# A change to a kernel

A Trainium2 kernel in raw Bass. Each change is traced through the code before it is run; then its result is given, and at the end why.

## The inputs

From the reference program:

~~~python
kernel_name = 'mk_sandwich_d1_jaxref_r2_a8ec8b'
~~~

The reference program's inputs, by name, type and shape:

~~~text
L0_attn_x: float32 [8, 2048, 512]
L0_attn_Wq: float32 [512, 512]
L0_attn_bq: float32 [512]
L0_attn_Wk: float32 [512, 512]
L0_attn_bk: float32 [512]
L0_attn_Wv: float32 [512, 512]
L0_attn_bv: float32 [512]
L0_attn_Wo: float32 [512, 512]
L0_attn_bo: float32 [512]
L0_ffn_attn_mask: bool [2048, 2048]
L0_ffn_Wg: float32 [512, 16]
L0_ffn_Wq: float32 [16, 512, 64]
L0_ffn_bq: float32 [16, 64]
L0_ffn_Wkv: float32 [16, 512, 128]
L0_ffn_bkv: float32 [16, 128]
L0_ffn_Wo: float32 [16, 64, 512]
L0_ffn_bo: float32 [512]
L0_ffn_ln_g: float32 [512]
L0_ffn_ln_b: float32 [512]
~~~

## The kernel

This version passes the check below. Lines that stand in the diff are not repeated here, as marked.

~~~python
from contextlib import ExitStack
import concourse.bass as bass
from concourse import mybir
F32 = mybir.dt.float32
F32R = mybir.dt.float32r
ALU = mybir.AluOpType
ACT = mybir.ActivationFunctionType
AX = mybir.AxisListType
P = 128
B, S, E = 8, 2048, 512
H = 16
D = E // H
EC = E // P
NT = B * S // P
NV = NT // 2
EPS = 1e-5
SCALE = 1.0 / float(D) ** 0.5
OFF = -float(2 ** 100)
DMA = 16
def fused(nc, xa, xr, wq, wk, wv, wo, wq0, wk0, wv0, bo, ln_g, ln_b, v_d, out):
    with ExitStack() as ctx:
        def sb(name, shape, dt=F32):
            return ctx.enter_context(nc.sbuf_tensor(name, shape, dt))
        def sem(name):
            return ctx.enter_context(nc.semaphore(name))
        def bank(name):
            return ctx.enter_context(nc.psum_tensor(name, [P, E], F32))
        wk_hi, wk_lo = sb("wk_hi", [P, EC, E], F32R), sb("wk_lo", [P, EC, E], F32R)
# ... lines 29 to 37 stand in the diff
        g_row = sb("g_row", [P, E])
        b_row = sb("b_row", [P, E])
        minus_half = sb("minus_half", [P, 2])
        x_in = [sb(f"x_in{i}", [P, 2, E]) for i in range(2)]
        xn = [sb(f"xn{i}", [P, E]) for i in range(2)]
        xT_hi = [sb(f"xT_hi{i}", [P, EC, P], F32R) for i in range(2)]
# ... lines 44 to 51 stand in the diff
        pT = [sb(f"pT{i}", [P, 16, 32]) for i in range(2)]
        top = sb("top", [P, 16, 2])
        total = sb("total", [P, 16, 2])
# ... lines 55 to 82 stand in the diff
        aggr_done = {k: sem(f"aggr_done{k}") for k in "XABC"}
        var_done = {k: sem(f"var_done{k}") for k in "XABC"}
        root_done = {k: sem(f"root_done{k}") for k in "XABC"}
        minus_done = {k: sem(f"minus_done{k}") for k in "XABC"}
        shift_done = {k: sem(f"shift_done{k}") for k in "XABC"}
        xn_done = sem("xn_done")
        t_ready = sem("t_ready")
        xhi_done = sem("xhi_done")
        xlo_done = sem("xlo_done")
        k_ready = sem("k_ready")
        q_ready = sem("q_ready")
        v_ready = sem("v_ready")
        s_ready = sem("s_ready")
        o_ready = sem("o_ready")
        y_ready = sem("y_ready")
        kT_done = sem("kT_done")
        qT_done = sem("qT_done")
        vtok_done = sem("vtok_done")
        v_stored = [sem(f"v_stored{i}") for i in range(2)]
        v_moved = [sem(f"v_moved{i}") for i in range(2)]
        k_moved = [sem(f"k_moved{i}") for i in range(2)]
        p_moved = [sem(f"p_moved{i}") for i in range(2)]
        top_done = sem("top_done")
        sub_done = sem("sub_done")
        exp_done = sem("exp_done")
        total_done = sem("total_done")
        inv_done = sem("inv_done")
        norm_done = sem("norm_done")
        pT_done = sem("pT_done")
        ohi_done = sem("ohi_done")
        olo_done = sem("olo_done")
        lny_done = sem("lny_done")
        x1_done = sem("x1_done")
        lnx_done = sem("lnx_done")
        zg_done = sem("zg_done")
        z_done = sem("z_done")
# ... lines 119 to 126 stand in the diff
        def pair(v):
            return 0 <= v < NV
        block = ctx.enter_context(nc.Block())
        @block.sync
        def _(sp):
# ... lines 132 to 158 stand in the diff
                    if t >= 2:
                        sp.wait_ge(o_ready, t - 1)
                    sp.dma_start(v_key[t % 2][:, :, :],
                                 v_d[t % 2].rearrange("(r w) (h d) -> (w h) r d", w=8, d=D)).then_inc(v_moved[t % 2], DMA)
                t = s
                if tile(t):
                    sp.wait_ge(kT_done, t + 1)
# ... lines 166 to 175 stand in the diff
                    sp.wait_ge(pT_done, t + 1)
# ... lines 177 to 186 stand in the diff
                    if 2 <= v < NV:
                        sp.wait_ge(xn_done, 2 * (v - 1))
                        load_x(v)
                else:
                    v = (s - 2) // 2
                    if 2 <= v < NV:
                        sp.wait_ge(x1_done, 2 * (v - 1))
                        load_r(v)
                t = s
                if tile(t):
                    sp.wait_ge(vtok_done, t + 1)
                    if t >= 2:
                        sp.wait_ge(v_moved[t % 2], DMA * (t // 2))
                    sp.dma_start(v_d[t % 2], v_tok[t % 2][:, :]).then_inc(v_stored[t % 2], DMA)
            for i in range(2):
                sp.wait_ge(stored[i], NV // 2 * DMA)
        @block.gpsimd
        def _(pool):
            def root(k, v):
                pool.wait_ge(var_done[k], v + 1)
                nc.gpsimd.tensor_tensor(rs[k][:, v % 2, :], ve[k][:, :], minus_half[:, :], ALU.pow).then_inc(root_done[k], 1)
            for k in "kqv":
                nc.gpsimd.memset(w_0[k][0:1, 0, :], 0.0)
# ... lines 210 to 234 stand in the diff
                    root("A", v)
                t = s - 1
                if tile(t):
                    pool.wait_ge(inv_done, t + 1)
                    nc.gpsimd.tensor_tensor(probs[t % 2][:, :, :, :].rearrange("p i u k -> p (i u) k"),
                                            probs[t % 2][:, :, :, :].rearrange("p i u k -> p (i u) k"),
                                            inv[t % 2][:, :, :].rearrange("p i u -> p (i u)").unsqueeze(2).to_broadcast([P, 32, H]),
                                            ALU.mult).then_inc(norm_done, 1)
                v = (s - 4) // 2
                if s % 2 == 0 and pair(v):
# ... lines 245 to 251 stand in the diff
                    root("B", v)
                    for j in range(2):
                        pool.wait_ge(zg_done, 2 * v + j + 1)
                        nc.gpsimd.tensor_tensor(z[:, j, :], z[:, j, :], b_row[:, :], ALU.add).then_inc(z_done, 1)
                v = (s - 6) // 2
                if s % 2 == 0 and pair(v):
# ... lines 258 to 264 stand in the diff
                    if v >= 2:
                        pool.wait_ge(xn_done, 2 * (v - 1))
                    root("X", v)
        @block.vector
        def _(dve):
            def moments(k, v, scale=1.0, eps=EPS):
                dve.wait_ge(stats_done[k], 2 * (v + 1))
                if v:
                    dve.wait_ge(minus_done[k], v)
                for j in range(2):
                    nc.vector.bn_aggr(mv[k][:, j, :], st[k][:, j, :]).then_inc(aggr_done[k], 1)
                dve.wait_ge(aggr_done[k], 2 * (v + 1))
                if v:
                    dve.wait_ge(root_done[k], v)
                if scale == 1.0:
                    nc.vector.tensor_scalar(ve[k][:, :], mv[k][:, :, 1], eps, None, ALU.add).then_inc(var_done[k], 1)
                else:
# ... lines 282 to 288 stand in the diff
            def even_out(n, k):
                dve.wait_ge(w_loaded[k], 3 * DMA)
                nc.vector.tensor_tensor(raw[k][:, 0, :], raw[k][:, 0, :], w_0[k][:, 0, :], ALU.subtract).then_inc(w_even, 1)
                nc.vector.tensor_tensor(raw[k][:, 1:EC, :], raw[k][:, 1:EC, :],
# ... lines 293 to 353 stand in the diff
                    nc.vector.tensor_reduce(total[:, :, :].rearrange("p i u -> p (i u)"),
                                            probs[t % 2][:, :, :, :].rearrange("p i u k -> p (i u) k"), AX.X, ALU.add
                                            ).then_inc(total_done, 1)
                    dve.wait_ge(total_done, 2 * t + 1)
                    nc.vector.reciprocal(total[:, :, :], total[:, :, :]).then_inc(total_done, 1)
# ... lines 359 to 371 stand in the diff
                    if t >= 2:
                        dve.wait_ge(p_moved[t % 2], 4 * DMA * (t // 2))
                    nc.vector.transpose(pT[t % 2][:, :, :], probs[t % 2][:, :, :, :].rearrange("p i u k -> p i (u k)")
                                        ).then_inc(pT_done, 1)
                v = (s + 4) // 2
                if s % 2 == 0 and 1 <= v < NV:
                    x_moments(v)
                t = s
                if tile(t):
                    dve.wait_ge(q_ready, t + 1)
                    if t >= 2:
                        dve.wait_ge(s_ready, t - 1)
                    nc.vector.transpose(qT[t % 2][:, :, :].rearrange("p n h -> p h n"),
                                        ps_q[:, :].rearrange("p (h d) -> p h d", d=D)).then_inc(qT_done, 1)
                v = (s - 5) // 2
                if s % 2 == 1 and pair(v):
                    for j in range(2):
                        dve.wait_ge(lnx_done, 2 * v + j + 1)
                        nc.vector.tensor_tensor(z[:, j, :], z[:, j, :], g_row[:, :], ALU.mult).then_inc(zg_done, 1)
        @block.scalar
        def _(act):
            def shift(k, v):
                act.wait_ge(aggr_done[k], 2 * (v + 1))
                nc.scalar.activation(nm[k][:, :], mv[k][:, :, 0], ACT.Copy, scale=-1.0).then_inc(minus_done[k], 1)
                act.wait_ge(minus_done[k], v + 1)
                act.wait_ge(root_done[k], v + 1)
                for j in range(2):
                    nc.scalar.activation(sh[k][:, v % 2, j:j + 1], nm[k][:, j:j + 1], ACT.Identity,
                                         scale=rs[k][:, v % 2, j:j + 1]).then_inc(shift_done[k], 1)
            def scaled(dst, src, k, v, j):
                act.wait_ge(shift_done[k], 2 * (v + 1))
                return nc.scalar.activation(dst, src, ACT.Identity, bias=sh[k][:, v % 2, j:j + 1], scale=rs[k][:, v % 2, j:j + 1])
            def normalise(t):
# ... lines 405 to 430 stand in the diff
                    act.wait_ge(sub_done, t + 1)
                    nc.scalar.activation(probs[t % 2][:, :, :, :], probs[t % 2][:, :, :, :], ACT.Exp, scale=SCALE
                                         ).then_inc(exp_done, 1)
                t = s + 2
                if 2 <= t < NT:
                    normalise(t)
# ... lines 437 to 464 stand in the diff
        @block.tensor
        def _(pe):
            def transposes(t):
                pe.wait_ge(xn_done, t + 1)
                if t:
                    pe.wait_ge(xlo_done, t)
                for c in range(EC):
                    mm = nc.tensor.transpose(ps_t[:, c * P:(c + 1) * P], xn[t % 2][:, c * P:(c + 1) * P], ident[:, :])
                mm.then_inc(t_ready, 1)
            def project(t, ps, w_hi, w_lo, ready):
                x_hi, x_lo = xT_hi[t % 2], xT_lo[t % 2]
                for x, w in ((x_hi, w_hi), (x_lo, w_hi), (x_hi, w_lo)):
                    for e in range(EC):
# ... lines 478 to 484 stand in the diff
                    transposes(t)
                t = s - 1
                if tile(t):
                    pe.wait_ge(qT_done, t + 1)
                    pe.wait_ge(k_moved[t % 2], 4 * DMA * (t // 2 + 1))
                    if t:
                        pe.wait_ge(sub_done, t)
# ... lines 492 to 501 stand in the diff
                    pe.wait_ge(v_moved[t % 2], DMA * (t // 2 + 1))
                    pe.wait_ge(p_moved[t % 2], 4 * DMA * (t // 2 + 1))
                    if t:
# ... lines 505 to 547 stand in the diff
    v_d = nc.dram_tensor("v_d", (2, P, E), F32, kind="Internal").ap()
    fused(nc, xa, xr, wq, wk, wv, wo, wq0, wk0, wv0, bo, ln_g, ln_b, v_d, out)
def kernel(**inputs):
    import numpy as np
    from concourse import bacc
    from concourse.bass_utils import run_bass_kernel_spmd
    x = np.asarray(inputs["L0_attn_x"])
    laid = {"xa": x.reshape(B, 8, 2, 4, 2, 4, 4, E).transpose(0, 1, 5, 6, 3, 4, 2, 7).reshape(NV, P, 2, E),
            "xr": x.reshape(B, H, 8, 2, 4, 2, E).transpose(0, 2, 4, 5, 1, 3, 6).reshape(NV, P, 2, E)}
    for n in "qkv":
        w = np.asarray(inputs[f"L0_attn_W{n}"]).T
        laid[f"w{n}0"] = w[0]
        laid[f"w{n}"] = np.concatenate([np.asarray(inputs[f"L0_attn_b{n}"])[None], w[1:]]).reshape(EC, P, E).transpose(1, 0, 2)
    laid["wo"] = np.asarray(inputs["L0_attn_Wo"]).T.reshape(4, EC, D, E).transpose(0, 2, 1, 3).reshape(P, EC, E)
    laid["bo"] = inputs["L0_attn_bo"]
    laid["ln_g"], laid["ln_b"] = inputs["L0_ffn_ln_g"], inputs["L0_ffn_ln_b"]
    order = ["xa", "xr", "wq", "wk", "wv", "wo", "wq0", "wk0", "wv0", "bo", "ln_g", "ln_b"]
    arrays = {f"in_{n}": np.ascontiguousarray(laid[n]) for n in order}
    nc = bacc.Bacc("TRN2", target_bir_lowering=False, num_devices=1)
    args = [nc.dram_tensor(n, a.shape, mybir.dt.from_np(a.dtype), kind="ExternalInput").ap()
            for n, a in arrays.items()]
    out = nc.dram_tensor("out_0", (NV, P, 2, E), F32, kind="ExternalOutput").ap()
    build(nc, *args, out)
    got = run_bass_kernel_spmd(nc, [arrays], core_ids=[0])
    y = got.results[0]["out_0"].reshape(B, 8, 4, 2, H, 2, E)
    return np.ascontiguousarray(y.transpose(0, 4, 1, 5, 2, 3, 6)).reshape(B, S, E)
~~~

## The check

Each version is built for the chip and then run in the instruction-level simulator with its race detector on. The run must end, and the outputs must be finite and agree with the reference within bounds. A version can fail by a data race, a semaphore race, a deadlock, NaN or inf, wrong values, a read of memory that it has not written, or a refusal by the build. The simulator fills memory that was never written with NaN and refuses most reads of bytes that still belong to an earlier tile.

## Change 1, to the kernel above

~~~diff
--- before.py
+++ after.py
@@ -29,9 +29,7 @@
         wq_hi, wq_lo = sb("wq_hi", [P, EC, E], F32R), sb("wq_lo", [P, EC, E], F32R)
         wv_hi, wv_lo = sb("wv_hi", [P, EC, E], F32R), sb("wv_lo", [P, EC, E], F32R)
         wo_hi, wo_lo = sb("wo_hi", [P, EC, E], F32R), sb("wo_lo", [P, EC, E], F32R)
-        bo_raw = sb("bo_raw", [2 * D, E])
-        bo_split = sb("bo_split", [P, E], F32R)
-        ones = sb("ones", [P, P], F32R)
+        bo_row = sb("bo_row", [P, E])
         ident = sb("ident", [P, P])
         block_of = sb("block_of", [P, 4, 2])
         own = sb("own", [P, 2])
@@ -44,8 +42,8 @@
         xT_lo = [sb(f"xT_lo{i}", [P, EC, P], F32R) for i in range(2)]
         kT = [sb(f"kT{i}", [P, 32, H]) for i in range(2)]
         qT = [sb(f"qT{i}", [P, 32, H]) for i in range(2)]
-        k_bd = [sb(f"k_bd{i}", [P, 4, E]) for i in range(2)]
-        p_bd = [sb(f"p_bd{i}", [P, 4, E]) for i in range(2)]
+        k_bd = sb("k_bd", [P, 2, 2, E])
+        p_bd = sb("p_bd", [P, 2, 2, E])
         v_tok = [sb(f"v_tok{i}", [P, E]) for i in range(2)]
         v_key = [sb(f"v_key{i}", [P, 16, D]) for i in range(2)]
         probs = [sb(f"probs{i}", [P, 16, 2, H]) for i in range(2)]
@@ -55,28 +53,30 @@
         inv = [sb(f"inv{i}", [P, 16, 2]) for i in range(2)]
         oT_hi = [sb(f"oT_hi{i}", [P, EC, P], F32R) for i in range(2)]
         oT_lo = [sb(f"oT_lo{i}", [P, EC, P], F32R) for i in range(2)]
-        res = [sb(f"res{i}", [P, 2, E]) for i in range(2)]
-        x1 = [sb(f"x1_{i}", [P, 2, E]) for i in range(2)]
+        res = sb("res", [P, 2, 2, E])
+        x1 = sb("x1", [P, 3, 2, E])
         z = sb("z", [P, 2, E])
-        o_sb = [sb(f"o_sb{i}", [P, 2, E]) for i in range(2)]
+        o_sb = sb("o_sb", [P, 2, 2, E])
         st = {k: sb(f"st{k}", [P, 2, 6]) for k in "XABC"}
         mv = {k: sb(f"mv{k}", [P, 2, 2]) for k in "XABC"}
         ve = {k: sb(f"ve{k}", [P, 2]) for k in "XABC"}
         rs = {k: sb(f"rs{k}", [P, 2, 2]) for k in "XABC"}
         nm = {k: sb(f"nm{k}", [P, 2]) for k in "XABC"}
         sh = {k: sb(f"sh{k}", [P, 2, 2]) for k in "XABC"}
-        ps_t, ps_k, ps_q, ps_v = bank("ps_t"), bank("ps_k"), bank("ps_q"), bank("ps_v")
-        ps_s, ps_o = bank("ps_s"), bank("ps_o")
-        ps_y = [bank(f"ps_y{i}") for i in range(2)]
+        ps_t, ps_kv, ps_q, ps_y = bank("ps_t"), bank("ps_kv"), bank("ps_q"), bank("ps_y")
+        ps_s = ctx.enter_context(nc.psum_tensor("ps_s", [P, 2, E], F32))
+        ps_o = ctx.enter_context(nc.psum_tensor("ps_o", [P, 2, E], F32))
         w_loaded = {k: sem(f"w{k}_loaded") for k in "kqvo"}
         w0_loaded = sem("w0_loaded")
         w_even = sem("w_even")
         w_cast = sem("w_cast")
         w_split = sem("w_split")
-        bd_zeroed = sem("bd_zeroed")
+        k_zeroed = sem("k_zeroed")
+        p_zeroed = sem("p_zeroed")
         b_loaded = sem("b_loaded")
         consts = sem("consts")
-        bo_done = sem("bo_done")
+        own_done = sem("own_done")
+        y_done = sem("y_done")
         x_loaded = [sem(f"x_loaded{i}") for i in range(2)]
         r_loaded = [sem(f"r_loaded{i}") for i in range(2)]
         stats_done = {k: sem(f"stats_done{k}") for k in "XABC"}
@@ -119,8 +119,9 @@
         lnz_done = sem("lnz_done")
         out_done = sem("out_done")
         stored = [sem(f"stored{i}") for i in range(2)]
-        raw = {"k": k_bd[0], "q": k_bd[1], "v": p_bd[0], "o": p_bd[1]}
-        w_0 = {"k": z, "q": o_sb[0], "v": o_sb[1]}
+        raw = {"k": x1[:, 0:2, :, :].rearrange("p a b e -> p (a b) e"), "q": res[:, :, :, :].rearrange("p a b e -> p (a b) e"),
+               "v": o_sb[:, :, :, :].rearrange("p a b e -> p (a b) e"), "o": k_bd[:, :, :, :].rearrange("p a b e -> p (a b) e")}
+        w_0 = {"k": z[:, :, :], "q": p_bd[:, 0, :, :], "v": p_bd[:, 1, :, :]}
         slots = range(-4, NT + 8)
         def tile(t):
             return 0 <= t < NT
@@ -132,27 +133,28 @@
             def load_x(v):
                 sp.dma_start(x_in[v % 2][:, :, :], xa[v]).then_inc(x_loaded[v % 2], DMA)
             def load_r(v):
-                sp.dma_start(res[v % 2][:, :, :], xr[v]).then_inc(r_loaded[v % 2], DMA)
-            load_x(0)
+                sp.dma_start(res[:, v % 2, :, :], xr[v]).then_inc(r_loaded[v % 2], DMA)
+            for j in range(2):
+                sp.dma_start(x_in[0][:, j, :], xa[0][:, j, :]).then_inc(x_loaded[0], DMA)
             sp.wait_ge(consts, 1)
             for k, w, w0 in (("k", wk, wk0), ("q", wq, wq0), ("v", wv, wv0)):
-                sp.dma_start(raw[k][:, :, :], w).then_inc(w_loaded[k], DMA)
+                sp.dma_start(raw[k], w).then_inc(w_loaded[k], DMA)
                 row = w0.rearrange("(a f) -> a f", a=1)
                 sp.dma_start(w_0[k][1:P, 0, :], row.broadcast_to([P - 1, E])).then_inc(w_loaded[k], DMA)
                 sp.dma_start(w_0[k][:, 1, :], row.broadcast_to([P, E])).then_inc(w_loaded[k], DMA)
-            sp.dma_start(raw["o"][:, :, :], wo).then_inc(w_loaded["o"], DMA)
             load_x(1)
-            for row in (0, D):
-                sp.dma_start(bo_raw[row:row + 1, :], bo.rearrange("(a f) -> a f", a=1)).then_inc(b_loaded, DMA)
+            sp.dma_start(raw["o"], wo).then_inc(w_loaded["o"], DMA)
+            sp.dma_start(bo_row[:, :], bo.rearrange("(a f) -> a f", a=1).broadcast_to([P, E])).then_inc(b_loaded, DMA)
             sp.dma_start(g_row[:, :], ln_g.rearrange("(a f) -> a f", a=1).broadcast_to([P, E])).then_inc(b_loaded, DMA)
             sp.dma_start(b_row[:, :], ln_b.rearrange("(a f) -> a f", a=1).broadcast_to([P, E])).then_inc(b_loaded, DMA)
+            sp.wait_ge(w_split, 2)
             load_r(0)
             load_r(1)
             for s in slots:
                 v = (s - 7) // 2
                 if s % 2 == 1 and pair(v):
                     sp.wait_ge(out_done, 2 * (v + 1))
-                    sp.dma_start(out[v], o_sb[v % 2][:, :, :]).then_inc(stored[v % 2], DMA)
+                    sp.dma_start(out[v], o_sb[:, v % 2, :, :]).then_inc(stored[v % 2], DMA)
                 t = s - 1
                 if tile(t):
                     sp.wait_ge(v_stored[t % 2], DMA * (t // 2 + 1))
@@ -166,10 +168,10 @@
                     if t >= 2:
                         sp.wait_ge(s_ready, t - 1)
                     else:
-                        sp.wait_ge(bd_zeroed, t + 1)
+                        sp.wait_ge(k_zeroed, 1)
                     for g in range(4):
                         rows = slice(32 * g, 32 * g + 32)
-                        sp.dma_start(k_bd[t % 2][rows, g, :], kT[t % 2][rows, :, :].rearrange("p n h -> p (n h)")
+                        sp.dma_start(k_bd[rows, t % 2, g % 2, :], kT[t % 2][rows, :, :].rearrange("p n h -> p (n h)")
                                      ).then_inc(k_moved[t % 2], DMA)
                 t = s - 1
                 if tile(t):
@@ -177,10 +179,10 @@
                     if t >= 2:
                         sp.wait_ge(o_ready, t - 1)
                     else:
-                        sp.wait_ge(bd_zeroed, t + 3)
+                        sp.wait_ge(p_zeroed, 1)
                     for c in range(4):
                         rows = slice(32 * c, 32 * c + 32)
-                        sp.dma_start(p_bd[t % 2][rows, c, :], pT[t % 2][rows, :, :].rearrange("p n h -> p (n h)")
+                        sp.dma_start(p_bd[rows, t % 2, c % 2, :], pT[t % 2][rows, :, :].rearrange("p n h -> p (n h)")
                                      ).then_inc(p_moved[t % 2], DMA)
                 if s % 2 == 1:
                     v = (s + 1) // 2 + 2
@@ -210,25 +212,24 @@
             nc.gpsimd.drain().then_inc(consts, 1)
             nc.gpsimd.memset(minus_half[:, :], -0.5).then_inc(consts, 1)
             nc.gpsimd.memset(ident[:, :], 0.0).then_inc(consts, 1)
-            nc.gpsimd.memset(ones[:, :].bitcast(F32), 1.0).then_inc(consts, 1)
-            nc.gpsimd.memset(bo_split[:, :].bitcast(F32), 0.0).then_inc(consts, 1)
             nc.gpsimd.memset(block_of[:, :, :], 1.0).then_inc(consts, 1)
             for i in range(2):
                 nc.gpsimd.memset(xn[i][:, 0:1], 1.0).then_inc(consts, 1)
-            pool.wait_ge(consts, 8)
+            pool.wait_ge(consts, 6)
             nc.gpsimd.affine_select(out=ident[:, :], in_=ident[:, :], compare_op=ALU.not_equal, fill=1.0,
                                     base=0, pattern=[[-1, P]], channel_multiplier=1).then_inc(consts, 1)
-            pool.wait_ge(consts, 9)
+            pool.wait_ge(consts, 7)
             nc.gpsimd.affine_select(out=block_of[:, :, :], in_=block_of[:, :, :], compare_op=ALU.is_ge, fill=0.0,
                                     base=0, pattern=[[-32, 4], [-H, 2]], channel_multiplier=1).then_inc(consts, 1)
-            pool.wait_ge(consts, 10)
+            pool.wait_ge(consts, 8)
             nc.gpsimd.affine_select(out=block_of[:, :, :], in_=block_of[:, :, :], compare_op=ALU.is_ge, fill=0.0,
                                     base=H - 1, pattern=[[32, 4], [H, 2]], channel_multiplier=-1).then_inc(consts, 1)
             root("X", 0)
-            for i, buf in enumerate((k_bd[0], k_bd[1], p_bd[0], p_bd[1])):
-                pool.wait_ge(w_split, i + 1)
-                nc.gpsimd.memset(buf[:, :, :], 0.0).then_inc(bd_zeroed, 1)
-            pool.wait_ge(b_loaded, 4 * DMA)
+            pool.wait_ge(w_even, 6)
+            nc.gpsimd.memset(p_bd[:, :, :, :], 0.0).then_inc(p_zeroed, 1)
+            pool.wait_ge(w_split, 4)
+            nc.gpsimd.memset(k_bd[:, :, :, :], 0.0).then_inc(k_zeroed, 1)
+            pool.wait_ge(b_loaded, 3 * DMA)
             for s in slots:
                 v = (s - 4) // 2
                 if s % 2 == 0 and pair(v):
@@ -245,7 +246,7 @@
                     pool.wait_ge(r_loaded[v % 2], DMA * (v // 2 + 1))
                     for j in range(2):
                         pool.wait_ge(lny_done, 2 * v + j + 1)
-                        nc.gpsimd.tensor_tensor(x1[v % 2][:, j, :], x1[v % 2][:, j, :], res[v % 2][:, j, :], ALU.add
+                        nc.gpsimd.tensor_tensor(x1[:, v % 3, j, :], x1[:, v % 3, j, :], res[:, v % 2, j, :], ALU.add
                                                 ).then_inc(x1_done, 1)
                 v = (s - 5) // 2
                 if s % 2 == 1 and pair(v):
@@ -258,7 +259,7 @@
                     root("C", v)
                     for j in range(2):
                         pool.wait_ge(lnz_done, 2 * v + j + 1)
-                        nc.gpsimd.tensor_tensor(o_sb[v % 2][:, j, :], o_sb[v % 2][:, j, :], x1[v % 2][:, j, :], ALU.add
+                        nc.gpsimd.tensor_tensor(o_sb[:, v % 2, j, :], o_sb[:, v % 2, j, :], x1[:, v % 3, j, :], ALU.add
                                                 ).then_inc(out_done, 1)
                 v = (s + 4) // 2
                 if s % 2 == 0 and 1 <= v < NV:
@@ -282,7 +283,7 @@
                     nc.vector.tensor_scalar(ve[k][:, :], mv[k][:, :, 1], scale, eps, ALU.mult, ALU.add
                                             ).then_inc(var_done[k], 1)
             def x_moments(v):
-                dve.wait_ge(x_loaded[v % 2], DMA * (v // 2 + 1))
+                dve.wait_ge(x_loaded[v % 2], DMA * (v // 2 + 1 + (v % 2 == 0)))
                 for j in range(2):
                     nc.vector.bn_stats(st["X"][:, j, :], x_in[v % 2][:, j, :]).then_inc(stats_done["X"], 1)
                 moments("X", v)
@@ -293,61 +294,72 @@
                                         w_0[k][:, 1, :].unsqueeze(1).to_broadcast([P, EC - 1, E]), ALU.subtract).then_inc(w_even, 1)
             def low(n, k, hi, lo):
                 dve.wait_ge(w_cast, n + 1)
-                nc.vector.tensor_tensor(lo[:, :, :], raw[k][:, :, :], hi[:, :, :].bitcast(F32), ALU.subtract).then_inc(w_split, 1)
+                nc.vector.tensor_tensor(lo[:, :, :], raw[k], hi[:, :, :].bitcast(F32), ALU.subtract).then_inc(w_split, 1)
+            def x_low(t):
+                dve.wait_ge(xhi_done, t + 1)
+                nc.vector.tensor_tensor(xT_lo[t % 2][:, :, :], ps_t[:, :].rearrange("p (c n) -> p c n", n=P),
+                                        xT_hi[t % 2][:, :, :].bitcast(F32), ALU.subtract).then_inc(xlo_done, 1)
             x_moments(0)
             even_out(0, "k")
             even_out(1, "q")
             low(0, "k", wk_hi, wk_lo)
+            x_low(0)
             even_out(2, "v")
             low(1, "q", wq_hi, wq_lo)
             low(2, "v", wv_hi, wv_lo)
             low(3, "o", wo_hi, wo_lo)
-            dve.wait_ge(consts, 11)
-            nc.vector.tensor_reduce(own[:, :], block_of[:, :, :].rearrange("p c u -> p u c"), AX.X, ALU.add).then_inc(bo_done, 1)
-            dve.wait_ge(b_loaded, 4 * DMA)
-            for row in (0, D):
-                nc.vector.tensor_copy(bo_split[row:row + 1, :], bo_raw[row:row + 1, :]).then_inc(bo_done, 1)
-            dve.wait_ge(bo_done, 3)
-            nc.vector.tensor_tensor(bo_split[D:D + 1, :], bo_raw[D:D + 1, :], bo_split[D:D + 1, :].bitcast(F32), ALU.subtract
-                                    ).then_inc(bo_done, 1)
+            dve.wait_ge(consts, 9)
+            nc.vector.tensor_reduce(own[:, :], block_of[:, :, :].rearrange("p c u -> p u c"), AX.X, ALU.add).then_inc(own_done, 1)
+            dve.wait_ge(b_loaded, 3 * DMA)
+            dve.wait_ge(own_done, 1)
             for s in slots:
                 t = s - 3
                 if tile(t):
+                    v = t // 2
                     dve.wait_ge(y_ready, t + 1)
-                    nc.vector.bn_stats(st["A"][:, t % 2, :], ps_y[t % 2][:, :]).then_inc(stats_done["A"], 1)
+                    if v >= 3:
+                        dve.wait_ge(out_done, 2 * (v - 3) + t % 2 + 1)
+                    nc.vector.tensor_tensor(x1[:, v % 3, t % 2, :], ps_y[:, :], bo_row[:, :], ALU.add).then_inc(y_done, 1)
+                t = s + 1
+                if 1 <= t < NT:
+                    x_low(t)
+                t = s - 3
+                if tile(t):
+                    v = t // 2
+                    dve.wait_ge(y_done, t + 1)
+                    nc.vector.bn_stats(st["A"][:, t % 2, :], x1[:, v % 3, t % 2, :]).then_inc(stats_done["A"], 1)
                     if t % 2 == 1:
-                        moments("A", t // 2)
-                t = s + 1
-                if tile(t):
-                    dve.wait_ge(xhi_done, t + 1)
-                    nc.vector.tensor_tensor(xT_lo[t % 2][:, :, :], ps_t[:, :].rearrange("p (c n) -> p c n", n=P),
-                                            xT_hi[t % 2][:, :, :].bitcast(F32), ALU.subtract).then_inc(xlo_done, 1)
-                t = s - 1
-                if tile(t):
-                    scores = ps_s[:, :].rearrange("p (i k) -> p i k", k=H)
+                        moments("A", v)
+                t = s - 1
+                if tile(t):
+                    scores = ps_s[:, :, 0:E // 2].rearrange("p r (i k) -> p r i k", k=H)
+                    tops = top[:, :, :].rearrange("p (r i) u -> p r (i u)", r=2)
                     dve.wait_ge(s_ready, t + 1)
-                    nc.vector.tensor_reduce(top[:, :, :].rearrange("p i u -> p (i u)"), scores, AX.X, ALU.max).then_inc(top_done, 1)
+                    nc.vector.tensor_reduce(tops, scores, AX.X, ALU.max).then_inc(top_done, 1)
                     dve.wait_ge(top_done, t + 1)
-                    nc.vector.tensor_tensor(probs[t % 2][:, :, :, :].rearrange("p i u k -> p (i u) k"), scores,
-                                            top[:, :, :].rearrange("p i u -> p (i u)").unsqueeze(2).to_broadcast([P, 32, H]),
-                                            ALU.subtract).then_inc(sub_done, 1)
+                    nc.vector.tensor_tensor(probs[t % 2][:, :, :, :].rearrange("p (r i) u k -> p r (i u) k", r=2), scores,
+                                            tops.unsqueeze(3).to_broadcast([P, 2, 16, H]), ALU.subtract).then_inc(sub_done, 1)
                 t = s - 2
                 if tile(t):
                     dve.wait_ge(ohi_done, t + 1)
-                    nc.vector.tensor_tensor(oT_lo[t % 2][:, :, :], ps_o[:, :].rearrange("p (c n) -> p c n", n=P),
-                                            oT_hi[t % 2][:, :, :].bitcast(F32), ALU.subtract).then_inc(olo_done, 1)
-                v = (s - 5) // 2
-                if s % 2 == 1 and pair(v):
-                    for j in range(2):
+                    nc.vector.tensor_tensor(oT_lo[t % 2][:, :, :].rearrange("p a (r n) -> p r a n", r=2),
+                                            ps_o[:, :, 0:E // 2].rearrange("p r (a n) -> p r a n", a=EC),
+                                            oT_hi[t % 2][:, :, :].rearrange("p a (r n) -> p r a n", r=2).bitcast(F32),
+                                            ALU.subtract).then_inc(olo_done, 1)
+                def middle_stats(j):
+                    v = (s - 5) // 2
+                    if s % 2 == 1 and pair(v):
                         dve.wait_ge(x1_done, 2 * v + j + 1)
-                        nc.vector.bn_stats(st["B"][:, j, :], x1[v % 2][:, j, :]).then_inc(stats_done["B"], 1)
-                    moments("B", v, 1.0 + EPS, EPS * EPS)
-                v = (s - 6) // 2
-                if s % 2 == 0 and pair(v):
-                    for j in range(2):
+                        nc.vector.bn_stats(st["B"][:, j, :], x1[:, v % 3, j, :]).then_inc(stats_done["B"], 1)
+                        if j == 1:
+                            moments("B", v, 1.0 + EPS, EPS * EPS)
+                    v = (s - 6) // 2
+                    if s % 2 == 0 and pair(v):
                         dve.wait_ge(z_done, 2 * v + j + 1)
                         nc.vector.bn_stats(st["C"][:, j, :], z[:, j, :]).then_inc(stats_done["C"], 1)
-                    moments("C", v)
+                        if j == 1:
+                            moments("C", v)
+                middle_stats(0)
                 t = s - 1
                 if tile(t):
                     dve.wait_ge(exp_done, t + 1)
@@ -359,13 +371,14 @@
                     dve.wait_ge(total_done, 2 * t + 2)
                     nc.vector.tensor_tensor(inv[t % 2][:, :, :], total[:, :, :], own[:, :].unsqueeze(1).to_broadcast([P, 16, 2]),
                                             ALU.mult).then_inc(inv_done, 1)
+                middle_stats(1)
                 t = s
                 if tile(t):
                     dve.wait_ge(k_ready, t + 1)
                     if t >= 2:
                         dve.wait_ge(k_moved[t % 2], 4 * DMA * (t // 2))
                     nc.vector.transpose(kT[t % 2][:, :, :].rearrange("p n h -> p h n"),
-                                        ps_k[:, :].rearrange("p (h d) -> p h d", d=D)).then_inc(kT_done, 1)
+                                        ps_kv[:, :].rearrange("p (h d) -> p h d", d=D)).then_inc(kT_done, 1)
                 t = s - 1
                 if tile(t):
                     dve.wait_ge(norm_done, t + 1)
@@ -405,26 +418,30 @@
                 if t >= 2:
                     act.wait_ge(t_ready, t - 1)
                 scaled(xn[t % 2][:, 1:E], x_in[t // 2 % 2][:, t % 2, 1:E], "X", t // 2, t % 2).then_inc(xn_done, 1)
+            def x_high(t):
+                act.wait_ge(t_ready, t + 1)
+                nc.scalar.activation(xT_hi[t % 2][:, :, :], ps_t[:, :].rearrange("p (c n) -> p c n", n=P), ACT.Copy
+                                     ).then_inc(xhi_done, 1)
             shift("X", 0)
-            act.wait_ge(consts, 8)
+            act.wait_ge(consts, 6)
             normalise(0)
             normalise(1)
+            x_high(0)
             for n, (k, hi) in enumerate((("k", wk_hi), ("q", wq_hi), ("v", wv_hi), ("o", wo_hi))):
                 if k == "o":
                     act.wait_ge(w_loaded[k], DMA)
                 else:
                     act.wait_ge(w_even, 2 * (n + 1))
-                nc.scalar.activation(hi[:, :, :], raw[k][:, :, :], ACT.Copy).then_inc(w_cast, 1)
+                nc.scalar.activation(hi[:, :, :], raw[k], ACT.Copy).then_inc(w_cast, 1)
             for s in slots:
                 t = s + 1
-                if tile(t):
-                    act.wait_ge(t_ready, t + 1)
-                    nc.scalar.activation(xT_hi[t % 2][:, :, :], ps_t[:, :].rearrange("p (c n) -> p c n", n=P), ACT.Copy
-                                         ).then_inc(xhi_done, 1)
+                if 1 <= t < NT:
+                    x_high(t)
                 t = s - 2
                 if tile(t):
                     act.wait_ge(o_ready, t + 1)
-                    nc.scalar.activation(oT_hi[t % 2][:, :, :], ps_o[:, :].rearrange("p (c n) -> p c n", n=P), ACT.Copy
+                    nc.scalar.activation(oT_hi[t % 2][:, :, :].rearrange("p a (r n) -> p r a n", r=2),
+                                         ps_o[:, :, 0:E // 2].rearrange("p r (a n) -> p r a n", a=EC), ACT.Copy
                                          ).then_inc(ohi_done, 1)
                 t = s - 1
                 if tile(t):
@@ -437,28 +454,26 @@
                 v = (s - 4) // 2
                 if s % 2 == 0 and pair(v):
                     shift("A", v)
-                    if v >= 2:
-                        act.wait_ge(out_done, 2 * (v - 1))
-                    for j in range(2):
-                        scaled(x1[v % 2][:, j, :], ps_y[j][:, :], "A", v, j).then_inc(lny_done, 1)
+                    for j in range(2):
+                        scaled(x1[:, v % 3, j, :], x1[:, v % 3, j, :], "A", v, j).then_inc(lny_done, 1)
                 v = (s - 5) // 2
                 if s % 2 == 1 and pair(v):
                     shift("B", v)
                     for j in range(2):
-                        scaled(z[:, j, :], x1[v % 2][:, j, :], "B", v, j).then_inc(lnx_done, 1)
+                        scaled(z[:, j, :], x1[:, v % 3, j, :], "B", v, j).then_inc(lnx_done, 1)
                 v = (s - 6) // 2
                 if s % 2 == 0 and pair(v):
                     shift("C", v)
                     if v >= 2:
                         act.wait_ge(stored[v % 2], DMA * (v // 2))
                     for j in range(2):
-                        scaled(o_sb[v % 2][:, j, :], z[:, j, :], "C", v, j).then_inc(lnz_done, 1)
+                        scaled(o_sb[:, v % 2, j, :], z[:, j, :], "C", v, j).then_inc(lnz_done, 1)
                 t = s
                 if tile(t):
                     act.wait_ge(v_ready, t + 1)
                     if t >= 2:
                         act.wait_ge(v_stored[t % 2], DMA * (t // 2))
-                    nc.scalar.activation(v_tok[t % 2][:, :], ps_v[:, :], ACT.Copy).then_inc(vtok_done, 1)
+                    nc.scalar.activation(v_tok[t % 2][:, :], ps_kv[:, :], ACT.Copy).then_inc(vtok_done, 1)
                 v = (s + 4) // 2
                 if s % 2 == 0 and 1 <= v < NV:
                     shift("X", v)
@@ -478,7 +493,7 @@
                         mm = nc.tensor.matmul(ps[:, :], x[:, e, :], w[:, e, :], start=x is x_hi and w is w_hi and e == 0,
                                               stop=w is w_lo and e == EC - 1)
                 mm.then_inc(ready, 1)
-            pe.wait_ge(consts, 11)
+            pe.wait_ge(consts, 9)
             for s in slots:
                 t = s + 1
                 if tile(t):
@@ -492,10 +507,12 @@
                     for a in range(4):
                         for c in range(4):
                             n = 8 * a + 2 * c
-                            mm = nc.tensor.matmul(ps_s[32 * c:32 * c + 32, a * P:(a + 1) * P],
-                                                  qT[t % 2][:, n:n + 2, :].rearrange("p n h -> p (n h)"),
-                                                  k_bd[t % 2][:, :, n * H:n * H + 32], start=True, stop=True,
-                                                  tile_position=(0, 32 * c), skip_group_check=True)
+                            for r in range(2):
+                                half = slice(64 * r, 64 * r + 64)
+                                mm = nc.tensor.matmul(ps_s[32 * c:32 * c + 32, r, a * 64:a * 64 + 64],
+                                                      qT[t % 2][half, n:n + 2, :].rearrange("p n h -> p (n h)"),
+                                                      k_bd[half, t % 2, :, n * H:n * H + 32], start=True, stop=True,
+                                                      tile_position=(64 * r, 32 * c), skip_group_check=True)
                     mm.then_inc(s_ready, 1)
                 t = s - 2
                 if tile(t):
@@ -505,43 +522,41 @@
                         pe.wait_ge(olo_done, t)
                     for a in range(4):
                         for g in range(4):
-                            n = 4 * a + g
-                            mm = nc.tensor.matmul(ps_o[32 * g:32 * g + 32, a * P:(a + 1) * P],
-                                                  v_key[t % 2][:, 4 * g + a, :], p_bd[t % 2][:, :, 32 * n:32 * n + 32],
-                                                  start=True, stop=True, tile_position=(0, 32 * g), skip_group_check=True)
+                            n = 8 * (g // 2) + 2 * a + g % 2
+                            for r in range(2):
+                                half = slice(64 * r, 64 * r + 64)
+                                mm = nc.tensor.matmul(ps_o[32 * g:32 * g + 32, r, a * 64:a * 64 + 64],
+                                                      v_key[t % 2][half, 4 * g + a, :], p_bd[half, t % 2, :, 32 * n:32 * n + 32],
+                                                      start=True, stop=True, tile_position=(64 * r, 32 * g), skip_group_check=True)
                     mm.then_inc(o_ready, 1)
                 t = s
                 if tile(t):
                     pe.wait_ge(xlo_done, t + 1)
                     if t:
-                        pe.wait_ge(kT_done, t)
+                        pe.wait_ge(vtok_done, t)
                     else:
                         pe.wait_ge(w_split, 1)
-                    project(t, ps_k, wk_hi, wk_lo, k_ready)
+                    project(t, ps_kv, wk_hi, wk_lo, k_ready)
                     if t:
                         pe.wait_ge(qT_done, t)
                     else:
                         pe.wait_ge(w_split, 2)
                     project(t, ps_q, wq_hi, wq_lo, q_ready)
+                    pe.wait_ge(kT_done, t + 1)
+                    if t == 0:
+                        pe.wait_ge(w_split, 3)
+                    project(t, ps_kv, wv_hi, wv_lo, v_ready)
+                t = s - 2
+                if tile(t):
+                    pe.wait_ge(olo_done, t + 1)
                     if t:
-                        pe.wait_ge(vtok_done, t)
+                        pe.wait_ge(y_done, t)
                     else:
-                        pe.wait_ge(w_split, 3)
-                    project(t, ps_v, wv_hi, wv_lo, v_ready)
-                t = s - 2
-                if tile(t):
-                    pe.wait_ge(olo_done, t + 1)
-                    if t >= 2:
-                        pe.wait_ge(lny_done, t - 1)
-                    else:
-                        pe.wait_ge(bo_done, 4)
                         pe.wait_ge(w_split, 4)
-                    ps = ps_y[t % 2]
-                    nc.tensor.matmul(ps[:, :], ones[:, :], bo_split[:, :], start=True, stop=False)
                     o_hi, o_lo = oT_hi[t % 2], oT_lo[t % 2]
                     for o, w in ((o_hi, wo_hi), (o_lo, wo_hi), (o_hi, wo_lo)):
                         for a in range(EC):
-                            mm = nc.tensor.matmul(ps[:, :], o[:, a, :], w[:, a, :], start=False,
+                            mm = nc.tensor.matmul(ps_y[:, :], o[:, a, :], w[:, a, :], start=o is o_hi and w is wo_hi and a == 0,
                                                   stop=w is wo_lo and a == EC - 1)
                     mm.then_inc(y_ready, 1)
 def build(nc, xa, xr, wq, wk, wv, wo, wq0, wk0, wv0, bo, ln_g, ln_b, out):
~~~

### Trace

**1. Hunks in order.**
- Buffers: `bo_row` replaces `bo_raw`, `bo_split`, `ones`. `k_bd`, `p_bd` become `[P, 2, 2, E]`; `res`, `o_sb` single tensors; `x1` three pair slots.
- PSUM: `ps_kv` shared, one `ps_y`, two-bank `ps_s` and `ps_o`.
- Semaphores: `k_zeroed`, `p_zeroed`, `own_done`, `y_done`.
- `raw`, `w_0`: weights staged in `x1`, `res`, `o_sb`, `k_bd`, `z`, `p_bd`.
- SP: split first x load, reordered loads, wait on `w_split`.
- GpSimd: `consts` renumbered, two memsets.
- Vector: `x_low`, bias add, regrouped softmax, `middle_stats`.
- Scalar: `x_high`, in-place `x1`.
- Tensor: half-height row tiles; k and v through one bank.

**2. Space.** PSUM: four single banks plus 2 + 2 is 8. SBUF: `k_bd` and `p_bd` go from 32 KiB to 16 KiB, `x1` grows 4 KiB, the bias buffers shrink. Net smaller.

**3. Constant counts.** `consts`: drain 1, `minus_half` 2, `ident` 3, `block_of` 4, `xn` 5 and 6, selects 7, 8, 9. Waits 6, 7, 8, 9 match. `b_loaded` gets three DMAs, 48, as waited. `x_loaded[0]` gets 32 for pair 0; the wait is 16·(0+1+1) = 32, pair 2 gives 48, and odd pairs keep 16·(v//2+1). Two DMAs share the semaphore, but only the full sum is waited on.

**4. Are staged weights overwritten early?**
- `res` (q): `load_r` follows `sp.wait_ge(w_split, 2)`; Vector's second `low` is q, and the cast of q precedes it through `w_cast`.
- `p_bd` (rows of q and v): memset after `w_even` 6, when all `even_out` calls have finished.
- `k_bd` (o): memset after `w_split` 4; the DMAs into it wait `k_zeroed` 1.
- `x1` (k), `o_sb` (v), `z`: first rewritten at slots 3, 6 and 5, downstream of `y_ready`, whose matmuls wait `w_split` 4.

All five are ordered by an increment on the last reader.

**5. Does the prologue lock?** Scalar runs `shift`, two `normalise`, then `x_high(0)`, which needs `t_ready` 1. Tensor at s = -1 needs `consts` 9 and `xn_done` 1. GpSimd posts both selects and root X before its memsets. Vector does `low(0)`, needing the k cast that follows `x_high(0)`, then `x_low(0)`. No arrow goes back. Tensor's `transposes(1)` at s = 0 needs `xlo_done` 1, already produced. The loops start at t = 1, so each `xhi_done` count occurs once.

**6. Scores.** qT partition is 32g + d. For half r, rows 64r..64r+63 hold g = 2r, 2r+1, and `k_bd[rows, t % 2, g % 2]` puts each in its own 32 columns. Output is `[32, 64]` at columns a·64. Last a = 3 ends at 256, so `0:E // 2` is fully written on all four c. Do row tiles meet in one bank? The Trainium skill warns that different row tiles may not write the same PSUM bank at once; here r selects the bank (second index, 2 KiB each). Within one r, c selects the quadrant. Operands start at partition 0 or 64, matching `tile_position`.

**7. Softmax indices.** Per r, 16 groups are (a, g%2, u); `probs` index is i = 8r + 2a + g%2. `top` flattened as `(r i) u -> r (i u)` agrees. The broadcast subtract has three free dims, r, 16, H, within the three-dimensional patterns. It has one PSUM tensor input.

**8. Output.** `n = 8 * (g // 2) + 2 * a + g % 2` is that same i. For g = 3, a = 3: 8 + 6 + 1 = 15, columns 480..511, in range. Here r splits c: v_key partition is 32c + 16u + h, and `p_bd[rows, t % 2, c % 2]` gives columns (c%2, 32). `oT` column r·64 + (c%2)·32 + … equals 32c + …, so `p a (r n) -> p r a n` restores the old order. Banks again follow r. Scalar reads `ps_o` and Vector follows `ohi_done`, so those two do not overlap.

**9. Shared `ps_kv`.** k of t waits `vtok_done` t, so v of t-1 is copied out; v of t waits `kT_done` t+1, so Vector has read k. Can that wait lock? At slot s Vector before kT(s) needs `y_ready` of s-3 (end of Tensor's slot s-1), `xhi_done` s+2, `s_ready` s and `ohi_done` s-1, all fed from Tensor work earlier in slot s than the v projection. Middle statistics need `x1_done` (odd s) or `z_done` (even s) from GpSimd slot s-1. Scalar's `v_tok(s)` stands after the activations those need, so no cycle closes.

**10. `ps_y` and `x1`.** y of t waits `y_done` t. Vector adds at slot t+3, then waits `y_done` t+1 before `bn_stats`. Slot reuse at v = 3, t = 6: `out_done` ≥ 1, produced in GpSimd slot 6, while Vector is at slot 9. For t = 7, `out_done` ≥ 2. Last pair v = 63 waits 2·60 + 1 and 122. The final out add is the last reader, following B through z. Scalar's in-place normalisation waits `aggr_done` for both halves. The removed `lny_done` and `out_done` waits protected buffers now guarded by `y_done` and Vector's own `out_done` wait.

**11. Statistics split.** `middle_stats(0)` takes j = 0, `(1)` takes j = 1 and runs `moments`; each parity runs one of B or C. Counts remain two per pair. `own` is waited by `own_done` 1 before use. The bias is now an exact fp32 add, so the values hold.

**12. s_ready and o_ready.** One increment sits on the last r = 1 matmul. Does it cover r = 0 tiles? The Trainium skill states that matmuls start and complete in program order, even when tiles run concurrently, so it does.

**13. Weighing.** No fault was found in the counts, indices or orders. The riskiest access is the 64-row tiled write to `ps_s` and `ps_o`, closed by the r index that gives each row tile its own bank. Acceptance of a 64 by 32 fp32 tile by the builder is the residual doubt. The forecast is that the version should pass.

Verdict before the run: it passes the check (chance of passing: 85 in 100).

### Result

The version passed the check. It also gave the right result on a Trainium2 chip.

## Why change 1 passed

A near version deadlocked:

~~~text
DeadlockException: Deadlock detected!
simulate(): machine quiescent with 25 timeline(s) still parked — deadlock:
  core 0 I-10793: parked on SemWait { wait: SyncWait { sync_type: semaphore, id: 105, ant_name: Some("w_even"), wait_mode: sem_ge_imm, wait_value: Some(6), wait_reg: None }, receive_overhead_ns: 8 }
  core 0 I-14694: parked on SemWait { wait: SyncWait { sync_type: semaphore, id: 145, ant_name: Some("xlo_done"), wait_mode: sem_ge_imm, wait_value: Some(1), wait_reg: None }, receive_overhead_ns: 29 }
[cut]
~~~

From that version to this one:

~~~diff
--- before.py
+++ after.py
@@ -419,8 +419,13 @@
                     act.wait_ge(t_ready, t - 1)
                 scaled(xn[t % 2][:, 1:E], x_in[t // 2 % 2][:, t % 2, 1:E], "X", t // 2, t % 2).then_inc(xn_done, 1)
+            def x_high(t):
+                act.wait_ge(t_ready, t + 1)
+                nc.scalar.activation(xT_hi[t % 2][:, :, :], ps_t[:, :].rearrange("p (c n) -> p c n", n=P), ACT.Copy
+                                     ).then_inc(xhi_done, 1)
             shift("X", 0)
             act.wait_ge(consts, 6)
             normalise(0)
             normalise(1)
+            x_high(0)
             for n, (k, hi) in enumerate((("k", wk_hi), ("q", wq_hi), ("v", wv_hi), ("o", wo_hi))):
                 if k == "o":
@@ -431,8 +436,6 @@
             for s in slots:
                 t = s + 1
-                if tile(t):
-                    act.wait_ge(t_ready, t + 1)
-                    nc.scalar.activation(xT_hi[t % 2][:, :, :], ps_t[:, :].rearrange("p (c n) -> p c n", n=P), ACT.Copy
-                                         ).then_inc(xhi_done, 1)
+                if 1 <= t < NT:
+                    x_high(t)
                 t = s - 2
                 if tile(t):
~~~

The place most likely to break is the prologue. Vector now runs `x_low(0)` between `low(0, "k", wk_hi, wk_lo)` and `even_out(2, "v")`. `x_low(0)` waits for `xhi_done` 1, so Scalar must produce that before any weight cast that needs `even_out(2, "v")`. The line that keeps this right is `x_high(0)` after `normalise(1)`, ahead of the cast loop.

In the near version that activation stood only in `for s in slots:`, behind all four casts. Scalar's v cast waits `w_even` at 2·(2+1) = 6. Only `even_out(2, "v")` raises `w_even` from 4 to 6, and on Vector it stands behind `x_low(0)`, which waited for Scalar. This is a two-engine cycle.

The message fits: one parked wait is `w_even` 6, the other `xlo_done` 1. The first is likely Scalar's v cast, though Pool's `pool.wait_ge(w_even, 6)` waits for the same value; the message does not name the engine. The second is likely Tensor's `transposes(1)`. The remaining parked timelines are cut.

With the early call, `x_high(0)` needs only `t_ready` 1, from Tensor after `consts` 9 and `xn_done` 1, none of which needs a weight cast. The guard `if 1 <= t < NT:` keeps tile 0 from being done twice. The deciding rule is from the code: each engine's stream meets its waits in program order.

The trace in hindsight. The forecast was right. Step 5 decided it: it places `x_high(0)` before the casts and finds no arrow back, though it does not name the `w_even` 6 wait that would close the cycle.

Step 4, "All five are ordered", is miscounted: it lists six buffers, `res`, `p_bd`, `k_bd`, `x1`, `o_sb` and `z`.

Step 5, "posts both selects", is wrong: there are three `affine_select` calls, raising `consts` to 7, 8 and 9, as step 3 counts.

The doubt in step 13 over acceptance of a 64 by 32 fp32 tile is settled: the build accepted it, and the result was right in the simulator and on the chip. No step rested on a left-out line.

To carry over. When one engine's first-tile work is moved into a prologue between weight steps, trace which engine feeds its wait and check that the producer stands before any wait on the steps that the move pushed later.
